# Row gathers planned one transfer at a time and paced against the main matmuls, with the products' sums taken off GPSIMD

A Trainium2 kernel in raw Bass, reviewed for correctness before it was run.

## The reference

~~~python
import numpy as np
import jax
import jax.numpy as jnp
def _softmax(x, axis=-1):
    return jax.nn.softmax(x, axis=axis)
def _gelu(x):
    return jax.nn.gelu(x, approximate=True)
def _silu(x):
    return jax.nn.silu(x)
def _sigmoid(x):
    return jax.nn.sigmoid(x)
def _layernorm(x, axis=-1, eps=1e-05):
    m = jnp.mean(x, axis=axis, keepdims=True)
    v = jnp.var(x, axis=axis, keepdims=True)
    return (x - m) / jnp.sqrt(v + eps)
def _scatter_add(tgt, idx, src, axis=0):
    return tgt.at[idx].add(src)
def _segment_sum(src, seg, n):
    return jax.ops.segment_sum(src, seg, n)
kernel_name = 'mk_dlrm_tower_d1_rec_r8_758a94'
def setup_inputs(seed: int=0):
    np.random.seed(seed)
    _w = jnp.asarray
    def _rec_inputs():
        import jax
        import jax.numpy as jnp
        _tk = jax.random.key(seed)
        dense_ctx = jax.random.normal(jax.random.fold_in(_tk, 190), (2048, 16), jnp.float32)
        ids = jnp.stack([jax.random.randint(jax.random.fold_in(_tk, 200 + f), (2048,), 0, v, jnp.int32) for f, v in enumerate([1000, 1250, 1000, 12500, 12500, 1000, 1000, 1000, 12500, 12500, 1000, 125000, 1250, 125000, 1000, 1250, 1250, 1250, 125000, 12500, 1000, 12500, 1250, 1000, 1000, 12500, 1000, 1000, 1000, 12500, 1000, 1000, 1000, 1000, 1000, 1000, 1000, 1250, 1250, 1000])], axis=1)
        tbl_0 = 0.05 * jax.random.normal(jax.random.fold_in(_tk, 500 + 0), (1000, 64), jnp.float32)
        tbl_1 = 0.05 * jax.random.normal(jax.random.fold_in(_tk, 500 + 1), (1250, 64), jnp.float32)
        tbl_2 = 0.05 * jax.random.normal(jax.random.fold_in(_tk, 500 + 2), (1000, 64), jnp.float32)
        tbl_3 = 0.05 * jax.random.normal(jax.random.fold_in(_tk, 500 + 3), (12500, 64), jnp.float32)
        tbl_4 = 0.05 * jax.random.normal(jax.random.fold_in(_tk, 500 + 4), (12500, 64), jnp.float32)
        tbl_5 = 0.05 * jax.random.normal(jax.random.fold_in(_tk, 500 + 5), (1000, 64), jnp.float32)
        tbl_6 = 0.05 * jax.random.normal(jax.random.fold_in(_tk, 500 + 6), (1000, 64), jnp.float32)
        tbl_7 = 0.05 * jax.random.normal(jax.random.fold_in(_tk, 500 + 7), (1000, 64), jnp.float32)
        tbl_8 = 0.05 * jax.random.normal(jax.random.fold_in(_tk, 500 + 8), (12500, 64), jnp.float32)
        tbl_9 = 0.05 * jax.random.normal(jax.random.fold_in(_tk, 500 + 9), (12500, 64), jnp.float32)
        tbl_10 = 0.05 * jax.random.normal(jax.random.fold_in(_tk, 500 + 10), (1000, 64), jnp.float32)
        tbl_11 = 0.05 * jax.random.normal(jax.random.fold_in(_tk, 500 + 11), (125000, 64), jnp.float32)
        tbl_12 = 0.05 * jax.random.normal(jax.random.fold_in(_tk, 500 + 12), (1250, 64), jnp.float32)
        tbl_13 = 0.05 * jax.random.normal(jax.random.fold_in(_tk, 500 + 13), (125000, 64), jnp.float32)
        tbl_14 = 0.05 * jax.random.normal(jax.random.fold_in(_tk, 500 + 14), (1000, 64), jnp.float32)
        tbl_15 = 0.05 * jax.random.normal(jax.random.fold_in(_tk, 500 + 15), (1250, 64), jnp.float32)
        tbl_16 = 0.05 * jax.random.normal(jax.random.fold_in(_tk, 500 + 16), (1250, 64), jnp.float32)
        tbl_17 = 0.05 * jax.random.normal(jax.random.fold_in(_tk, 500 + 17), (1250, 64), jnp.float32)
        tbl_18 = 0.05 * jax.random.normal(jax.random.fold_in(_tk, 500 + 18), (125000, 64), jnp.float32)
        tbl_19 = 0.05 * jax.random.normal(jax.random.fold_in(_tk, 500 + 19), (12500, 64), jnp.float32)
        tbl_20 = 0.05 * jax.random.normal(jax.random.fold_in(_tk, 500 + 20), (1000, 64), jnp.float32)
        tbl_21 = 0.05 * jax.random.normal(jax.random.fold_in(_tk, 500 + 21), (12500, 64), jnp.float32)
        tbl_22 = 0.05 * jax.random.normal(jax.random.fold_in(_tk, 500 + 22), (1250, 64), jnp.float32)
        tbl_23 = 0.05 * jax.random.normal(jax.random.fold_in(_tk, 500 + 23), (1000, 64), jnp.float32)
        tbl_24 = 0.05 * jax.random.normal(jax.random.fold_in(_tk, 500 + 24), (1000, 64), jnp.float32)
        tbl_25 = 0.05 * jax.random.normal(jax.random.fold_in(_tk, 500 + 25), (12500, 64), jnp.float32)
        tbl_26 = 0.05 * jax.random.normal(jax.random.fold_in(_tk, 500 + 26), (1000, 64), jnp.float32)
        tbl_27 = 0.05 * jax.random.normal(jax.random.fold_in(_tk, 500 + 27), (1000, 64), jnp.float32)
        tbl_28 = 0.05 * jax.random.normal(jax.random.fold_in(_tk, 500 + 28), (1000, 64), jnp.float32)
        tbl_29 = 0.05 * jax.random.normal(jax.random.fold_in(_tk, 500 + 29), (12500, 64), jnp.float32)
        tbl_30 = 0.05 * jax.random.normal(jax.random.fold_in(_tk, 500 + 30), (1000, 64), jnp.float32)
        tbl_31 = 0.05 * jax.random.normal(jax.random.fold_in(_tk, 500 + 31), (1000, 64), jnp.float32)
        tbl_32 = 0.05 * jax.random.normal(jax.random.fold_in(_tk, 500 + 32), (1000, 64), jnp.float32)
        tbl_33 = 0.05 * jax.random.normal(jax.random.fold_in(_tk, 500 + 33), (1000, 64), jnp.float32)
        tbl_34 = 0.05 * jax.random.normal(jax.random.fold_in(_tk, 500 + 34), (1000, 64), jnp.float32)
        tbl_35 = 0.05 * jax.random.normal(jax.random.fold_in(_tk, 500 + 35), (1000, 64), jnp.float32)
        tbl_36 = 0.05 * jax.random.normal(jax.random.fold_in(_tk, 500 + 36), (1000, 64), jnp.float32)
        tbl_37 = 0.05 * jax.random.normal(jax.random.fold_in(_tk, 500 + 37), (1250, 64), jnp.float32)
        tbl_38 = 0.05 * jax.random.normal(jax.random.fold_in(_tk, 500 + 38), (1250, 64), jnp.float32)
        tbl_39 = 0.05 * jax.random.normal(jax.random.fold_in(_tk, 500 + 39), (1000, 64), jnp.float32)
        _rk = jax.random.fold_in(_tk, 7)
        W_top1 = 0.0354441 * jax.random.normal(jax.random.fold_in(_tk, 801), (796, 512), jnp.float32)
        W_top2 = 0.0441942 * jax.random.normal(jax.random.fold_in(_tk, 802), (512, 256), jnp.float32)
        W_top3 = 0.0625 * jax.random.normal(jax.random.fold_in(_tk, 803), (256, 1), jnp.float32)
        b_top1 = jnp.zeros((512,), jnp.float32)
        b_top2 = jnp.zeros((256,), jnp.float32)
        return (dense_ctx, ids, tbl_0, tbl_1, tbl_2, tbl_3, tbl_4, tbl_5, tbl_6, tbl_7, tbl_8, tbl_9, tbl_10, tbl_11, tbl_12, tbl_13, tbl_14, tbl_15, tbl_16, tbl_17, tbl_18, tbl_19, tbl_20, tbl_21, tbl_22, tbl_23, tbl_24, tbl_25, tbl_26, tbl_27, tbl_28, tbl_29, tbl_30, tbl_31, tbl_32, tbl_33, tbl_34, tbl_35, tbl_36, tbl_37, tbl_38, tbl_39, W_top1, b_top1, W_top2, b_top2, W_top3)
    dense_ctx, ids, tbl_0, tbl_1, tbl_2, tbl_3, tbl_4, tbl_5, tbl_6, tbl_7, tbl_8, tbl_9, tbl_10, tbl_11, tbl_12, tbl_13, tbl_14, tbl_15, tbl_16, tbl_17, tbl_18, tbl_19, tbl_20, tbl_21, tbl_22, tbl_23, tbl_24, tbl_25, tbl_26, tbl_27, tbl_28, tbl_29, tbl_30, tbl_31, tbl_32, tbl_33, tbl_34, tbl_35, tbl_36, tbl_37, tbl_38, tbl_39, W_top1, b_top1, W_top2, b_top2, W_top3 = _rec_inputs()
    def _L0_rec_setup():
        import jax, jax.numpy as jnp
        import numpy as np
        def _pair_indices(num_fields):
            i_idx, j_idx = np.triu_indices(num_fields, k=1)
            return (jnp.asarray(i_idx), jnp.asarray(j_idx))
        key = jax.random.key(seed)
        k1, k2 = jax.random.split(key)
        B, F, D = (256, 40, 64)
        P = F * (F - 1) // 2
        x = jax.random.normal(k1, (B, F, D), dtype=jnp.float32)
        W = jax.random.normal(k2, (P, D, D), dtype=jnp.float32) * (1.0 / np.sqrt(D))
        return {'x': x, 'W': W}
    _L0_rec_all = _L0_rec_setup()
    _L0_rec_in = {k: v for k, v in _L0_rec_all.items() if k in ('W',)}
    del _L0_rec_all
    return {'dense_ctx': dense_ctx, 'ids': ids, 'tbl_0': tbl_0, 'tbl_1': tbl_1, 'tbl_2': tbl_2, 'tbl_3': tbl_3, 'tbl_4': tbl_4, 'tbl_5': tbl_5, 'tbl_6': tbl_6, 'tbl_7': tbl_7, 'tbl_8': tbl_8, 'tbl_9': tbl_9, 'tbl_10': tbl_10, 'tbl_11': tbl_11, 'tbl_12': tbl_12, 'tbl_13': tbl_13, 'tbl_14': tbl_14, 'tbl_15': tbl_15, 'tbl_16': tbl_16, 'tbl_17': tbl_17, 'tbl_18': tbl_18, 'tbl_19': tbl_19, 'tbl_20': tbl_20, 'tbl_21': tbl_21, 'tbl_22': tbl_22, 'tbl_23': tbl_23, 'tbl_24': tbl_24, 'tbl_25': tbl_25, 'tbl_26': tbl_26, 'tbl_27': tbl_27, 'tbl_28': tbl_28, 'tbl_29': tbl_29, 'tbl_30': tbl_30, 'tbl_31': tbl_31, 'tbl_32': tbl_32, 'tbl_33': tbl_33, 'tbl_34': tbl_34, 'tbl_35': tbl_35, 'tbl_36': tbl_36, 'tbl_37': tbl_37, 'tbl_38': tbl_38, 'tbl_39': tbl_39, 'W_top1': W_top1, 'b_top1': b_top1, 'W_top2': W_top2, 'b_top2': b_top2, 'W_top3': W_top3, 'L0_rec_W': _L0_rec_in['W']}
def reference(dense_ctx, ids, tbl_0, tbl_1, tbl_2, tbl_3, tbl_4, tbl_5, tbl_6, tbl_7, tbl_8, tbl_9, tbl_10, tbl_11, tbl_12, tbl_13, tbl_14, tbl_15, tbl_16, tbl_17, tbl_18, tbl_19, tbl_20, tbl_21, tbl_22, tbl_23, tbl_24, tbl_25, tbl_26, tbl_27, tbl_28, tbl_29, tbl_30, tbl_31, tbl_32, tbl_33, tbl_34, tbl_35, tbl_36, tbl_37, tbl_38, tbl_39, W_top1, b_top1, W_top2, b_top2, W_top3, L0_rec_W):
    import jax
    import jax.numpy as jnp
    def _L0_rec_ref(x, W):
        import jax, jax.numpy as jnp
        import numpy as np
        def _pair_indices(num_fields):
            i_idx, j_idx = np.triu_indices(num_fields, k=1)
            return (jnp.asarray(i_idx), jnp.asarray(j_idx))
        B, F, D = x.shape
        i_idx, j_idx = _pair_indices(F)
        vi = x[:, i_idx, :]
        vj = x[:, j_idx, :]
        viW = jnp.einsum('bpd,pde->bpe', vi, W)
        out = jnp.einsum('bpe,bpe->bp', viW, vj)
        return out
    e = jnp.stack([tbl_0[ids[:, 0]], tbl_1[ids[:, 1]], tbl_2[ids[:, 2]], tbl_3[ids[:, 3]], tbl_4[ids[:, 4]], tbl_5[ids[:, 5]], tbl_6[ids[:, 6]], tbl_7[ids[:, 7]], tbl_8[ids[:, 8]], tbl_9[ids[:, 9]], tbl_10[ids[:, 10]], tbl_11[ids[:, 11]], tbl_12[ids[:, 12]], tbl_13[ids[:, 13]], tbl_14[ids[:, 14]], tbl_15[ids[:, 15]], tbl_16[ids[:, 16]], tbl_17[ids[:, 17]], tbl_18[ids[:, 18]], tbl_19[ids[:, 19]], tbl_20[ids[:, 20]], tbl_21[ids[:, 21]], tbl_22[ids[:, 22]], tbl_23[ids[:, 23]], tbl_24[ids[:, 24]], tbl_25[ids[:, 25]], tbl_26[ids[:, 26]], tbl_27[ids[:, 27]], tbl_28[ids[:, 28]], tbl_29[ids[:, 29]], tbl_30[ids[:, 30]], tbl_31[ids[:, 31]], tbl_32[ids[:, 32]], tbl_33[ids[:, 33]], tbl_34[ids[:, 34]], tbl_35[ids[:, 35]], tbl_36[ids[:, 36]], tbl_37[ids[:, 37]], tbl_38[ids[:, 38]], tbl_39[ids[:, 39]]], axis=1)
    z = _L0_rec_ref(e, L0_rec_W)
    z = z.reshape(z.shape[0], -1)
    h = jnp.concatenate([z, dense_ctx], axis=1)
    h = jnp.maximum(h @ W_top1 + b_top1, 0.0)
    h = jnp.maximum(h @ W_top2 + b_top2, 0.0)
    y = h @ W_top3
    return y
_drawn_inputs = setup_inputs
def setup_inputs(seed=0):
    import zlib
    import numpy as np
    out = dict(_drawn_inputs(seed))
    spreads = {'b_top1': (0.0, 0.1), 'b_top2': (0.0, 0.1)}
    factors = {}
    for name, (base, spread) in spreads.items():
        noise = np.random.default_rng([zlib.crc32(name.encode()), seed]).standard_normal(out[name].shape)
        drawn = base * np.exp(spread * noise) if base else spread * noise
        out[name] = jnp.asarray(drawn.astype(out[name].dtype))
    for name, factor in factors.items():
        out[name] = (out[name] * factor).astype(out[name].dtype)
    return out
~~~

## The kernel before

This version passed the check below.

Parts that the change does not touch are left out, as marked.

~~~python
from contextlib import ExitStack
import concourse.bass as bass
import numpy as np
from concourse import mybir
ALU = mybir.AluOpType
ACT = mybir.ActivationFunctionType
AX = mybir.AxisListType
F32 = mybir.dt.float32
I32 = mybir.dt.int32
P = 128
FIELDS, DIM = 40, 64
DUOS = FIELDS // 2
QUADS = DUOS // 4
BLOCK = 512
SUBS = BLOCK // P
NB = 4
H1, H2 = 512, 256
M1, M2 = H1 // P, H2 // P
MOVED = [0, 4, 5, 7, 8]
FOLD = 2 * 8
GROUP = 4
HALF = GROUP // 2
X_SLOTS = 24
ROW_SLOTS = 12
WF_SLOTS, WR_SLOTS = 4, 2
U_SLOTS = 3
FPROD_SLOTS = 9
Z_SPARE = 2
RPROD_SLOTS = {'V': 2, 'A': 3, 'P': 2}
HOT = 4
HOT_PARTS = 125
HOT_FIELDS = [2 * (DUOS - 1 - n) + par for n in range(HOT) for par in range(2)]
TABLE_ROWS = {32: 1000, 33: 1000, 34: 1000, 35: 1000, 36: 1000, 37: 1250, 38: 1250, 39: 1000}
HOT_SPLIT = [TABLE_ROWS[f] // HOT_PARTS for f in HOT_FIELDS]
HOT_AT = [DIM * sum(HOT_SPLIT[:i]) for i in range(len(HOT_SPLIT) + 1)]
HOT_STEPS = [(2 * n + par, c) for n in range(HOT) for c in range(max(HOT_SPLIT[2 * n:2 * n + 2]))
             for par in range(2) if c < HOT_SPLIT[2 * n + par]]
HOT_END = [max(i for i, (h, _) in enumerate(HOT_STEPS) if h // 2 == n) + 1 for n in range(HOT)]
HOT_SLOTS = 14
# ... lines 40 to 46 left out
STANDING = standing_units()
CHUNKS_R = [(q, k) for q in range(QUADS) for k in range(MOVED[q])]
MOVING = [("R", c, s) for c in range(len(CHUNKS_R)) for s in range(SUBS)]
NF, NR = len(STANDING), len(MOVING)
NC = len(CHUNKS_R)
GROUPS = NF // GROUP
NT = 2 * NF
Z_TILES = 64
K_GROUPS = Z_TILES // (2 * GROUP)
ZF = -(-NT // Z_TILES)
Z_LAST = NT - Z_TILES * (ZF - 1)
R_PAIRS = NC * FOLD
ZR = -(-R_PAIRS // P)
ZK = ZF + ZR
ZB_SLOTS = ZR + 2
DENSE = 16
DENSE_CHUNK, DENSE_ROW = (ZF - 1, 96) if Z_LAST <= 48 else (ZK - 1, R_PAIRS % P)
# ... lines 64 to 74 left out
def z_place(t):
    k, r = divmod(t, Z_TILES)
    strips = z_strips(k)
    return k, r % strips, 2 * (r // strips)
def tile_pairs(f, half):
    kind, n, k = STANDING[f]
    if kind == "D":
        m = DUOS - 1 - (n - 1 if half == 0 else n)
        pair = (2 * m, 2 * m + 1)
        return (None, pair) if half == 0 else (pair, None)
    i, j = 2 * (DUOS - 1 - n) + half, 2 * (DUOS - 1 - k)
    return (i, j), (i, j + 1)
def moving_pair(c, half, e):
    q, k = CHUNKS_R[c]
    return 2 * (DUOS - 1 - 4 * q - e // 2) + e % 2, 2 * (DUOS - 1 - k) + half
def lay_standing(w):
    out = np.zeros((NF // HALF, P, HALF, P), np.float32)
    for f, (kind, _, _) in enumerate(STANDING):
        for half in range(2):
            for par, pair in enumerate(tile_pairs(f, half)):
                if pair is not None:
                    one = w[pair_index(*pair)]
                    out[f // HALF, half * DIM:(half + 1) * DIM, f % HALF, par * DIM:(par + 1) * DIM] = (
                        one.T if kind == "D" and half == 1 else one)
    return out.reshape(NF // HALF, P, HALF * P)
def lay_moving(w):
    out = np.zeros((NC, P, 8, DIM), np.float32)
    for c in range(NC):
        for half in range(2):
            for e in range(8):
                out[c, half * DIM:(half + 1) * DIM, e] = w[pair_index(*moving_pair(c, half, e))].T
    return out.reshape(NC, P, 8 * DIM)
def lay_mlp(w1, b1, w2, b2, w3):
    lay1 = np.zeros((P, ZK, H1), np.float32)
    for t in range(NT):
        k, strip, r = z_place(t)
        for par, pair in enumerate(tile_pairs(t // 2, t % 2)):
            if pair is not None:
                lay1[32 * strip + r + par, k] = w1[pair_index(*pair)]
    for c in range(NC):
        for a in range(FOLD):
            row = FOLD * c + a
            lay1[row % P, ZF + row // P] = w1[pair_index(*moving_pair(c, a // 8, a % 8))]
    n_pairs = FIELDS * (FIELDS - 1) // 2
    lay1[DENSE_ROW:DENSE_ROW + DENSE, DENSE_CHUNK] = w1[n_pairs:]
    lay2 = w2.reshape(M1, P, H2).transpose(1, 0, 2)
    return np.concatenate([lay1.reshape(P, -1), lay2.reshape(P, -1), b1.reshape(M1, P).T, b2.reshape(M2, P).T,
                           w3.reshape(M2, P).T], axis=1)
T_UNIT, T_SUMS, T_DUO, T_PASS, T_TURN = 0.846, 0.41 * GROUP, 0.44, 0.858, 0.17
T_PROD, T_VSUM, T_PART, T_COPY, T_RELU = 1.131, 1.127, 0.48, 0.58, 0.69
T_GATHER, T_ROWS, T_FOLD = 5.0, 2.5, 3.3
LAG_PE, LAG_DVE, LAG_ACT, LAG_POOL = 0.225, 0.15, 0.09, 0.08
T_FIRST = 4.3
T_HOT, T_BUILD, T_TABLE, T_TABLES = 0.423, 0.35, 5.5, 2.8
LEAD, LEAST, ROWS_LEAD = 4, 2, 3
STALL, GAP = 0.05, 0.2
MLP_GAP, MLP_PACE = 4, 14
AHEAD, BEHIND = 0, 6
A_MOST, P_MOST = 1.5, 2
def tail_of(b):
    return ([("zr", b, c) for c in range(ZR)] + [("l1", b, m) for m in range(M1)] +
            [("l2", b, m) for m in range(M2)] + [("l3", b, 0)])
class Plan:
    def __init__(self):
        self.order, self.pool, self.dve, self.act = [], [], [], []
        self.units, self.owner = [], {}
        self.pe_t, self.dve_t, self.act_t, self.pool_t = 0.0, 0.0, 0.0, T_FIRST
        self.prod_at, self.half_at, self.z_at = [], [], []
        self.rsum_at, self.copied, self.arrived, self.turned_at = {}, {}, {}, []
        self.bank_at = 0.0
        self.outstanding = {"A": [], "V": [], "P": []}
        self.queue = {e: [] for e in "VAP"}
        self.parts = []
        self.gathered, self.built = 2 * HOT, 0
        self.f_units, self.r_units = [], []
        self.rows_of = {}
        self.mode = "main"
        self.steps_at, self.builds_at = [], []
        self.uses_f = {n: max(f for f, (_, m, k) in enumerate(STANDING) if n in (m, k)) for n in range(DUOS)}
        self.uses_r = {n: max([r for r, (_, c, _) in enumerate(MOVING) if CHUNKS_R[c][1] == n], default=-1)
                       for n in range(DUOS)}
        self.quad_r = {q: max([r for r, (_, c, _) in enumerate(MOVING) if CHUNKS_R[c][0] == q], default=-1)
                       for q in range(QUADS)}
    def rows_free(self, v):
        old = v - ROW_SLOTS
        if old < 0:
            return 0.0
        if old < HOT:
            return self.builds_at[-1] if len(self.builds_at) == len(HOT_STEPS) else None
        if old >= len(self.turned_at):
            return None
        b, n = divmod(old, DUOS)
        at = self.turned_at[old]
        r = self.quad_r[n // 4]
        if r >= 0:
            if NR * b + r >= len(self.r_units):
                return None
            at = max(at, self.prod_at[self.r_units[NR * b + r]])
        return at
    def run_pool(self, until):
        while self.pool_t < until:
            v = self.gathered // 2
            free = self.rows_free(v) if v < DUOS * NB else None
            fold = self.queue["P"][0] if self.queue["P"] else None
            fold_at = max(self.pool_t, self.prod_at[fold]) if fold is not None else None
            gather_at = max(self.pool_t, free) if free is not None else None
            hurry = v - len(self.turned_at) < ROWS_LEAD
            if gather_at is not None and (fold is None or gather_at <= fold_at and hurry or gather_at + T_GATHER < fold_at):
                if gather_at >= until:
                    return
                self.pool.append(("gather", v, self.gathered % 2))
                self.pool_t = gather_at + T_GATHER
                self.gathered += 1
                if self.gathered % 2 == 0:
                    self.arrived[v] = self.pool_t + T_ROWS
            elif fold is not None:
                if fold_at >= until:
                    return
                self.fold()
            else:
                return
    def fold(self):
        u = self.queue["P"].pop(0)
        self.pool.append(("sum", u, 0))
        self.pool_t = max(self.pool_t, self.prod_at[u]) + T_FOLD
        self.rsum_at[u] = self.pool_t + LAG_POOL
    def part(self):
        u, j = self.parts.pop(0)
        self.act.append(("part", u, j))
        self.act_t = max(self.act_t, self.prod_at[u]) + T_PART
        if j + 2 == FOLD:
            self.rsum_at[u] = self.act_t + LAG_ACT
    def run_act(self, until):
        while self.parts and max(self.act_t, self.prod_at[self.parts[0][0]]) < until:
            self.part()
    def do_act(self, what, ready, time):
        self.run_act(ready)
        self.act.append(what)
        self.act_t = max(self.act_t, ready) + time
        return self.act_t + LAG_ACT
    def vsum(self):
        u = self.queue["V"].pop(0)
        self.dve.append(("sum", u))
        self.dve_t = max(self.dve_t, self.prod_at[u] - LAG_DVE) + T_VSUM
        self.rsum_at[u] = self.dve_t + LAG_DVE
    def slot_free(self, e):
        mine = [u for u in self.r_units if self.owner[u] == e]
        if len(mine) < RPROD_SLOTS[e]:
            return 0.0
        u = mine[-RPROD_SLOTS[e]]
        if u in self.rsum_at:
            return self.rsum_at[u]
        if e == "A":
            n = sum(w <= u for w, _ in self.parts)
            return max(self.act_t, self.prod_at[u]) + n * T_PART
        if e == "P":
            return max(self.pool_t, self.prod_at[u]) + T_FOLD * (1 + self.queue["P"].index(u))
        return self.dve_t + T_VSUM
    def take(self, u, ready):
        _, kind, n, _ = self.units[u]
        if kind == "R":
            b = self.units[u][0]
            ready = max(ready, *(self.arrived[v] for v in range(DUOS * b + 4 * CHUNKS_R[n][0], DUOS * b + 4 * CHUNKS_R[n][0] + 4)))
            self.owner_of(u, ready)
            e = self.owner[u]
        while self.queue["V"] and max(self.dve_t, self.prod_at[self.queue["V"][0]] - LAG_DVE) + GAP <= ready:
            self.vsum()
        if kind == "R":
            mine = [w for w in self.r_units if self.owner[w] == e]
            if len(mine) >= RPROD_SLOTS[e]:
                old = mine[-RPROD_SLOTS[e]]
                while old not in self.rsum_at:
                    if e == "A":
                        self.part()
                    elif e == "P":
                        self.run_pool(self.pool_t + 0.01) if self.queue["P"][0] != old else self.fold()
                    else:
                        self.vsum()
                ready = max(ready, self.rsum_at[old])
            self.r_units.append(u)
            self.queue[e].append(u)
            if e == "A":
                self.parts += [(u, j) for j in range(0, FOLD, 2)]
        else:
            f = len(self.f_units)
            if f >= FPROD_SLOTS:
                ready = max(ready, self.half_at[(f - FPROD_SLOTS) // HALF])
            self.f_units.append(u)
        self.dve.append(("prod", u))
        self.dve_t = max(self.dve_t, ready) + T_PROD
        self.prod_at.append(self.dve_t + LAG_DVE)
    def owner_of(self, u, ready):
        at = max(ready, self.dve_t)
        lead = self.gathered // 2 - len(self.turned_at)
        idle = self.rows_free(self.gathered // 2) is None if self.gathered // 2 < DUOS * NB else True
        backlog = len(self.parts) * T_PART + max(0.0, self.act_t - at)
        if self.slot_free("A") <= at and backlog <= A_MOST * T_PART * FOLD / 2:
            self.owner[u] = "A"
        elif self.slot_free("P") <= at and len(self.queue["P"]) < P_MOST and (lead >= ROWS_LEAD or idle):
            self.owner[u] = "P"
        else:
            self.owner[u] = "V"
        return self.owner[u]
    def turn_to(self, mode):
        if mode == "main":
            return 0.0
        if self.mode == mode == "sum":
            return 0.0
        return 2 * T_TURN if self.mode == "main" else T_TURN
    def duo_ready(self):
        v = len(self.turned_at)
        if v >= DUOS * NB:
            return None
        if v < HOT:
            return T_TABLE + T_TABLES * 2 * v
        if v not in self.arrived:
            return None
        if v >= X_SLOTS:
            b, n = divmod(v - X_SLOTS, DUOS)
            if NF * b + self.uses_f[n] >= len(self.f_units) or NR * b + self.uses_r[n] >= len(self.r_units):
                return None
        return max(self.arrived[v] + 0.06, self.bank_at)
    def do_duo(self):
        v = len(self.turned_at)
        b, n = divmod(v, DUOS)
        self.order.append(("duo", b, n))
        if v < HOT:
            self.dve.append(("hot", v))
            t = max(self.pe_t, self.bank_at)
            for i in range(HOT_END[v - 1] if v else 0, HOT_END[v]):
                while self.built < min(HOT_END[v] + HOT_SLOTS, len(HOT_STEPS)) and self.built <= i:
                    self.build()
                t = max(t, self.builds_at[i]) + T_HOT
                self.steps_at.append(t + LAG_PE)
            while self.built < min(HOT_END[v] + HOT_SLOTS, len(HOT_STEPS)):
                self.build()
            self.pe_t = t
        else:
            self.pe_t = max(self.pe_t + self.turn_to("turn"), self.duo_ready()) + T_DUO
        self.mode = "main" if v < HOT else "turn"
        self.turned_at.append(self.pe_t + LAG_PE)
        ready = self.turned_at[-1]
        if v >= X_SLOTS:
            old_b, old_n = divmod(v - X_SLOTS, DUOS)
            ready = max(ready, self.prod_at[self.f_units[NF * old_b + self.uses_f[old_n]]])
            if self.uses_r[old_n] >= 0:
                ready = max(ready, self.prod_at[self.r_units[NR * old_b + self.uses_r[old_n]]])
        self.copied[v] = self.bank_at = self.do_act(("copy", ("duo", b, n)), ready, T_COPY)
    def build(self):
        i = self.built
        ready = T_TABLE + T_TABLES * HOT_STEPS[i][0]
        if i >= HOT_SLOTS:
# ... lines 327 to 330 left out
    def do_sums(self, b, g):
        self.order.append(("sum", b, g))
        first = NF * b + GROUP * g
        t = self.pe_t + self.turn_to("sum")
        if g % K_GROUPS == 0 and self.z_at:
            t = max(t, self.z_at[-1])
        for h in range(2):
            t = max(t, self.prod_at[self.f_units[first + HALF * (h + 1) - 1]]) + T_SUMS / 2
            self.half_at.append(t + LAG_PE)
        self.pe_t, self.mode = t, "sum"
        if g % K_GROUPS == K_GROUPS - 1 or g == GROUPS - 1:
            k = g // K_GROUPS
            ready = self.half_at[-1]
            if b and k == Z_SPARE:
                ready = max(ready, self.done["l1", b - 1, M1 - 1])
            self.z_at.append(self.do_act(("z", b, k), ready, T_COPY))
    def step_ready(self, ev):
        what, b, n = ev
        at = self.bank_at
        if what == "zr":
            for u in self.r_units:
                if self.units[u][0] == b and FOLD * self.units[u][2] < P * (n + 1):
                    if u not in self.rsum_at:
                        return None
                    at = max(at, self.rsum_at[u])
        elif what == "l1":
            at = max(at, self.z_at[ZF * (b + 1) - 1]) if len(self.z_at) >= ZF * (b + 1) else None
        return at
    def do_step(self, ev):
        what, b, n = ev
        self.order.append(ev)
        if what == "zr":
            while self.step_ready(ev) is None:
                late = [u for u in self.r_units if u not in self.rsum_at and self.units[u][0] == b]
                e = self.owner[late[0]]
                if e == "A":
                    self.part()
                elif e == "V":
                    self.vsum()
                elif self.queue["P"]:
                    self.fold()
        passes = {"zr": T_DUO / T_PASS, "l1": ZK, "l2": M1, "l3": M2}[what]
        ready = self.step_ready(ev)
        self.pe_t = max(self.pe_t + self.turn_to("turn"), ready) + T_PASS * passes
        self.mode = "turn"
        self.done[ev] = self.pe_t + LAG_PE
        self.bank_at = self.do_act(("copy", ev), self.done[ev], T_COPY if what in ("zr", "l3") else T_RELU)
    def do_unit(self, unit):
        u = len(self.units)
        v = DUOS * unit[0] + (CHUNKS_R[unit[2]][1] if unit[1] == "R" else unit[2])
        t = max(self.pe_t, self.copied[v])
        if u >= U_SLOTS:
            at = self.prod_at[u - U_SLOTS]
            if at > t:
                t = at + 0.1
        self.units.append(unit)
        self.order.append(("unit", unit[0], u))
        self.pe_t, self.mode = t + T_UNIT, "main"
        self.take(u, self.pe_t + LAG_PE)
    def run(self):
        self.done = {}
        sums, mlp, last_step = [], [], -MLP_PACE
        for b in range(NB):
            base, f, r = DUOS * b, 0, 0
            while f < NF or r < NR:
                self.run_pool(self.pe_t)
                self.run_act(self.pe_t)
                u = len(self.units)
                turned = len(self.turned_at)
                need = base + STANDING[min(f, NF - 1)][1]
                ready_f = f < NF and need < turned
                ready_r = r < NR and base + CHUNKS_R[MOVING[r][1]][1] < turned and (
                    self.arrived.get(base + 4 * CHUNKS_R[MOVING[r][1]][0] + 3, 9e9) <= self.pe_t + 1)
                due = (f - 4) * NR / (NF - 8) - r
                relaxed = (self.slot_free("A") <= self.pe_t + T_UNIT and len(self.parts) <= 6) if ready_r else False
                if ready_r and (not ready_f or due >= BEHIND or due > 0 or due > -AHEAD and relaxed):
                    unit = (b, *MOVING[r])
                    if ready_f and 0 < due < BEHIND and not relaxed and len(self.queue["V"]) > 1:
                        unit = (b, *STANDING[f])
                elif ready_f:
                    unit = (b, *STANDING[f])
                else:
                    unit = None
                main_at = max(self.pe_t, self.prod_at[u - U_SLOTS] if u >= U_SLOTS else 0.0)
                stall = main_at - self.pe_t
                if unit:
                    v = base + (CHUNKS_R[unit[2]][1] if unit[1] == "R" else unit[2])
                    stall = max(stall, self.copied[v] - self.pe_t)
                sum_ready = None
                if sums:
# ... lines 421 to 424 left out
                if mlp and turned > need + LEAST:
                    step_at = self.step_ready(mlp[0])
                soon = self.pe_t + max(stall, 0.3)
                must_sum = sums and unit and unit[1] != "R" and (
                    len(self.f_units) + 1 - FPROD_SLOTS >= NF * sums[0][0] + GROUP * sums[0][1])
                must_step = mlp and any(ev[0] in ("zr", "l1") for ev in mlp) and sums and (
                    sums[0][1] >= K_GROUPS * (Z_SPARE + 1) - 1)
                if must_step:
                    what = "step"
                elif must_sum:
                    what = "sum"
                elif unit is None:
                    what = "duo" if duo_at is not None else "sum"
                    if duo_at is not None and sums and sum_ready < duo_at - 1:
                        what = "sum"
                elif turned < base + DUOS + LEAD and duo_at is not None and duo_at <= soon and turned <= need + LEAST and (
                        stall > STALL or turned <= need + 1 and f < NF and base + STANDING[min(f + 3, NF - 1)][1] >= turned):
                    what = "duo"
                elif step_at is not None and u - last_step >= MLP_PACE and step_at <= soon and (stall > 0 or self.mode != "main"):
                    what = "step"
                elif stall > STALL and sums and sum_ready <= soon:
                    what = "sum"
                elif stall > STALL and duo_at is not None and duo_at <= soon and turned <= need + LEAD:
# ... lines 448 to 486 left out
PLAN = Plan().run()
ORDER, POOL, OWNER, ALL = PLAN.order, PLAN.pool, PLAN.owner, PLAN.units
F_UNITS = [u for u, (_, kind, _, _) in enumerate(ALL) if kind != "R"]
R_UNITS = [u for u, (_, kind, _, _) in enumerate(ALL) if kind == "R"]
F_AT = {u: f for f, u in enumerate(F_UNITS)}
R_AT = {u: r for r, u in enumerate(R_UNITS)}
SUMMED = {e: [u for u in R_UNITS if OWNER[u] == e] for e in "VAP"}
SUM_AT = {u: i for e in "VAP" for i, u in enumerate(SUMMED[e])}
TURN_AT = {ev: i for i, ev in enumerate(ev for ev in ORDER if ev[0] in ("duo", "zr", "l1", "l2", "l3"))}
# ... lines 496 to 498 left out
LAST_USE = {(b, n): last_use(b, n) for b in range(NB) for n in range(DUOS)}
def last_rows_use(b, q):
    return max([u for u in R_UNITS if ALL[u][0] == b and CHUNKS_R[ALL[u][2]][0] == q], default=None)
ROWS_USE = {(b, q): last_rows_use(b, q) for b in range(NB) for q in range(QUADS)}
def dlrm_tower(nc, dense_t, ids, first_ids, tables, mlp_w, w_standing, w_moving, out):
    first_tail = TURN_AT["l1", NB - 1, 0]
    with ExitStack() as ctx:
        def sb(name, shape, dt=F32):
            return ctx.enter_context(nc.sbuf_tensor(name, shape, dt))
        def psum(name, shape):
            return ctx.enter_context(nc.psum_tensor(name, shape, F32))
        def sem(name):
            return ctx.enter_context(nc.semaphore(name))
# ... lines 512 to 565 left out
        def rows_turn(v):
            return v // ROW_SLOTS + (v % ROW_SLOTS >= HOT)
        def x_slot(b, n):
            return (DUOS * b + n) % X_SLOTS
        def z_slot(b, k):
            return (ZF * b + k) % (ZF + Z_SPARE) if k < ZF else k + Z_SPARE
        def zb_chunk(b, c):
            k, column = divmod(FOLD * c, P)
            return ZR * b + k, column
        def zb_free(engine, u):
            b, _, c, _ = ALL[u]
            k, _ = zb_chunk(b, c)
            if k >= ZB_SLOTS:
                engine.wait_ge(turned, TURN_AT["zr", *divmod(k - ZB_SLOTS, ZR)] + 1)
        def sums_at(u, first, count):
            b, _, c, s = ALL[u]
# ... lines 582 to 588 left out
        def _(sp):
            sp.dma_start(ids_all[:], ids).then_inc(ids_in, 16)
            def load_standing(c):
                if c >= WF_SLOTS:
                    sp.wait_ge(mains_done, F_UNITS[HALF * (c - WF_SLOTS + 1) - 1] + 1)
                sp.dma_start(wf_ring[:, c % WF_SLOTS, :],
                             w_standing[c % (NF // HALF)]).then_inc(wf_in[c % WF_SLOTS], 16)
            def load_moving(c):
                if c >= WR_SLOTS:
                    sp.wait_ge(mains_done, R_UNITS[SUBS * (c - WR_SLOTS + 1) - 1] + 1)
                sp.dma_start(wr_ring[:, c % WR_SLOTS, :], w_moving[c % NC]).then_inc(wr_in[c % WR_SLOTS], 16)
            for c in range(WF_SLOTS):
                load_standing(c)
            for c in range(min(WR_SLOTS, NC)):
                load_moving(c)
            for u, (b, kind, _, _) in enumerate(ALL):
                if kind == "R" and R_AT[u] % SUBS == SUBS - 1:
                    if R_AT[u] // SUBS + WR_SLOTS < NC * NB:
                        load_moving(R_AT[u] // SUBS + WR_SLOTS)
                elif kind != "R" and F_AT[u] % HALF == HALF - 1:
                    if F_AT[u] // HALF + WF_SLOTS < NF // HALF * NB:
                        load_standing(F_AT[u] // HALF + WF_SLOTS)
                if kind != "R" and F_AT[u] == 2 * GROUP:
                    sp.wait_ge(turned, TURN_AT["duo", 0, HOT - 1] + 1)
                    sp.dma_start(mlp_sb[:], mlp_w).then_inc(mlp_in, 16)
        @block.gpsimd
        def _(pool):
            nc.gpsimd.memset(ident[:], 0.0).then_inc(ident_zero, 1)
            pool.wait_ge(ident_zero, 1)
            nc.gpsimd.affine_select(out=ident[:], in_=ident[:], compare_op=ALU.not_equal, fill=1.0,
                                    base=0, pattern=[[-1, P]], channel_multiplier=1).then_inc(ident_done, 1)
            for i, split in enumerate(sorted(set(HOT_SPLIT))):
                nc.gpsimd.iota(row_of[:, i, 0:split], pattern=[[1, split]], base=0, channel_multiplier=split,
                               allow_small_or_imprecise_dtypes=True).then_inc(rows_known, 1)
            def gather(v, par):
                b, n = divmod(v, DUOS)
                if ROW_SLOTS <= v < ROW_SLOTS + HOT and par == 0:
                    pool.wait_ge(hot_built, len(HOT_STEPS))
                    pool.sem_inc(rows_free, 1)
                elif v >= ROW_SLOTS and par == 0:
                    old_b, old_n = divmod(v - ROW_SLOTS, DUOS)
                    pool.wait_ge(turned, TURN_AT["duo", old_b, old_n] + 1)
                    if ROWS_USE[old_b, old_n // 4] is not None:
                        pool.wait_ge(prods_done, ROWS_USE[old_b, old_n // 4] + 1)
                    pool.sem_inc(rows_free, 1)
                f = 2 * (DUOS - 1 - n) + par
                for s in range(SUBS):
                    nc.gpsimd.indirect_dma_start(
                        rows[:, v % ROW_SLOTS, s, par * DIM:(par + 1) * DIM], None, tables[f],
                        bass.IndirectOffsetOnAxis(ap=ids_all[:, SUBS * b + s, f:f + 1], axis=0),
                    ).then_inc(rows_in[v % ROW_SLOTS], 16)
            def sum_over_d(u):
                i = SUM_AT[u]
                of = products_of(u).rearrange("p h (e d) -> p (h e) d", d=DIM)
                pool.wait_ge(prods_done, u + 1)
                width, step = DIM // 2, 0
                while width > 1:
                    if step:
                        pool.wait_ge(fold_step, 5 * i + step)
                    nc.gpsimd.tensor_tensor(of[:, :, 0:width], of[:, :, 0:width], of[:, :, width:2 * width],
                                            ALU.add).then_inc(fold_step, 1)
                    width, step = width // 2, step + 1
                pool.wait_ge(fold_step, 5 * i + step)
                zb_free(pool, u)
                nc.gpsimd.tensor_tensor(sums_at(u, 0, FOLD).rearrange("p (a o) -> p a o", o=1),
                                        of[:, :, 0:1], of[:, :, 1:2], ALU.add).then_inc(r_sums["P"], 1)
            pool.wait_ge(ids_in, 16)
            for what, a, par in POOL:
                if what == "gather":
                    gather(a, par)
                else:
                    sum_over_d(a)
        @block.tensor
        def _(pe):
            def bank_for(ev, use):
                if use > first_tail:
                    return u_ps[:, use - first_tail - 1, :]
                if use:
                    pe.wait_ge(turn_read, use)
                return turn_ps
            def duo(b, n):
                ev = ("duo", b, n)
                bank = bank_for(ev, TURN_AT[ev])
                v = DUOS * b + n
                if v < HOT:
                    for i in range(HOT_END[v - 1] if v else 0, HOT_END[v]):
                        h, c = HOT_STEPS[i]
                        if c == 0:
                            pe.wait_ge(hot_in[h], 2 * 16)
                        pe.wait_ge(hot_built, i + 1)
                        at = HOT_AT[h] + DIM * c
                        op = pe.matmul(bank[h % 2 * DIM:(h % 2 + 1) * DIM, :], tables_sb[:, at:at + DIM],
                                       hot[0:HOT_PARTS, i % HOT_SLOTS, :], start=(c == 0),
                                       stop=(c == HOT_SPLIT[h] - 1))
                        op.then_inc(turned if i + 1 == HOT_END[v] else hot_used, 1)
                    return
                pe.wait_ge(rows_in[v % ROW_SLOTS], 2 * 16 * SUBS * rows_turn(v))
                for s in range(SUBS):
                    op = pe.transpose(bank[:, s * P:(s + 1) * P], rows[:, v % ROW_SLOTS, s, :], ident[:])
                op.then_inc(turned, 1)
            copied = set()
            def unit(b, u):
                _, kind, n, k = ALL[u]
                of = CHUNKS_R[n][1] if kind == "R" else n
                if (b, of) not in copied:
                    pe.wait_ge(turn_read, TURN_AT["duo", b, of] + 1)
                    copied.add((b, of))
                if kind == "R":
                    c = R_AT[u] // SUBS
                    if k == 0:
                        pe.wait_ge(wr_in[c % WR_SLOTS], 16 * (c // WR_SLOTS + 1))
# ... lines 700 to 707 left out
                for half in range(2):
                    on = slice(half * DIM, (half + 1) * DIM)
                    if kind == "R":
                        op = pe.matmul(u_ps[:, bank + half, :], x[on, x_slot(b, of), k * P:(k + 1) * P],
                                       wr_ring[on, c % WR_SLOTS, :], start=True, stop=True)
                    else:
                        m = n - 1 if kind == "D" and half == 0 else n
                        op = pe.matmul(u_ps[:, bank + half, :],
                                       wf_ring[on, c % WF_SLOTS, f % HALF * P:(f % HALF + 1) * P],
                                       x[on, x_slot(b, m), :], start=True, stop=True)
                op.then_inc(mains_done, 1)
            def sums(b, g):
                for t in range(2 * GROUP * g, 2 * GROUP * (g + 1)):
# ... lines 721 to 734 left out
            def turn_z(b, c):
# ... lines 736 to 738 left out
                for e in "VAP":
                    before = [u for u in SUMMED[e] if ALL[u][0] < b or (ALL[u][0] == b and FOLD * ALL[u][2] < P * (c + 1))]
                    if before:
                        pe.wait_ge(r_sums[e], len(before))
                for s in range(SUBS):
                    op = pe.transpose(bank[0:columns, s * P:(s + 1) * P], zb[:, (ZR * b + c) % ZB_SLOTS, s, 0:columns], ident[:])
# ... lines 745 to 794 left out
        def _(dve):
            nc.vector.memset(ones[:], 0.0).then_inc(ones_zero, 1)
            dve.wait_ge(ones_zero, 1)
            nc.vector.memset(ones[0:DIM, 30:31], 1.0)
            nc.vector.memset(ones[DIM:P, 31:32], 1.0).then_inc(ones_done, 1)
            landed = set()
            def build(i):
# ... lines 802 to 804 left out
                if i >= HOT_SLOTS:
# ... lines 806 to 808 left out
                    else:
                        dve.wait_ge(hot_used, old + 1 - sum(end <= old for end in HOT_END))
                split = sorted(set(HOT_SPLIT)).index(HOT_SPLIT[h])
                nc.vector.tensor_scalar(hot[0:HOT_PARTS, i % HOT_SLOTS, :], hot_ids[h][0:HOT_PARTS, :],
                                        row_of[0:HOT_PARTS, split, c:c + 1], None,
                                        ALU.is_equal).then_inc(hot_built, 1)
            dve.wait_ge(rows_known, len(set(HOT_SPLIT)))
            built = 0
            def products(u):
                b, kind, n, k = ALL[u]
                dve.wait_ge(mains_done, u + 1)
                bank = 2 * (u % U_SLOTS)
                if kind == "R":
# ... lines 822 to 826 left out
                    if (b, CHUNKS_R[n][0]) not in landed:
                        for slot in range(first, first + 4):
                            turn = rows_turn(DUOS * b + 4 * CHUNKS_R[n][0])
                            dve.wait_ge(rows_in[slot], 2 * 16 * SUBS * turn)
                        landed.add((b, CHUNKS_R[n][0]))
                    by = rows[:, first:first + 4, k, :].rearrange("p (o a) d -> p o a d", o=1)
# ... lines 833 to 862 left out
        def _(act):
# ... lines 864 to 870 left out
            def duo(b, n):
                bank = bank_of(("duo", b, n))
                v = DUOS * b + n
                if v >= X_SLOTS:
                    act.wait_ge(prods_done, LAST_USE[divmod(v - X_SLOTS, DUOS)] + 1)
                nc.scalar.copy(x[:, v % X_SLOTS, :], bank[:, :]).then_inc(turn_read, 1)
                if v == HOT - 1:
# ... lines 878 to 918 left out
            for h, f in enumerate(HOT_FIELDS):
# ... lines 920 to 922 left out
                act.dma_start(tables_sb[:, at:at + DIM * HOT_SPLIT[h]],
                              tables[f].rearrange("(p r) d -> p (r d)", p=HOT_PARTS)).then_inc(hot_in[h], 16)
            for what, *which in PLAN.act:
                if what == "part":
# ... lines 927 to 929 left out
                else:
# ... lines 931 to 935 left out
                    else:
                        layer(ev)
            act.wait_ge(y_out, 16 * NB)
def kernel(**inputs):
    import concourse.bacc as bacc
# ... lines 941 to 943 left out
    def dram(name, a):
        arrays[name] = np.ascontiguousarray(a)
        return nc.dram_tensor(name, a.shape, mybir.dt.from_np(arrays[name].dtype), kind="ExternalInput").ap()
# ... lines 947 to 957 left out
    out = nc.dram_tensor("out_y", (batch, 1), F32, kind="ExternalOutput").ap()
# ... lines 959 to 962 left out
~~~

## The change

The planner now schedules each indirect row gather separately, eight per duo, instead of in two lots of four. When the rows are far enough ahead, a gather is held back until a planned number of main matmul units has finished, so descriptor generation is spread evenly over the run. `P_MOST = 0` leaves GPSIMD with gathers only, and the sums of the moving products go to the Vector and Scalar engines. The arithmetic and the data layouts are meant to stay as they were.

~~~diff
--- before.py
+++ after.py
@@ -121,17 +121,18 @@
     return np.concatenate([lay1.reshape(P, -1), lay2.reshape(P, -1), b1.reshape(M1, P).T, b2.reshape(M2, P).T,
                            w3.reshape(M2, P).T], axis=1)
 T_UNIT, T_SUMS, T_DUO, T_PASS, T_TURN = 0.846, 0.41 * GROUP, 0.44, 0.858, 0.17
 T_PROD, T_VSUM, T_PART, T_COPY, T_RELU = 1.131, 1.127, 0.48, 0.58, 0.69
-T_GATHER, T_ROWS, T_FOLD = 5.0, 2.5, 3.3
+T_GATHER, T_ROWS, T_FOLD = 1.25, 2.5, 3.3
+T_PACE, AHEAD_OF = 1.7, 1.0
 LAG_PE, LAG_DVE, LAG_ACT, LAG_POOL = 0.225, 0.15, 0.09, 0.08
 T_FIRST = 4.3
 T_HOT, T_BUILD, T_TABLE, T_TABLES = 0.423, 0.35, 5.5, 2.8
 LEAD, LEAST, ROWS_LEAD = 4, 2, 3
 STALL, GAP = 0.05, 0.2
 MLP_GAP, MLP_PACE = 4, 14
 AHEAD, BEHIND = 0, 6
-A_MOST, P_MOST = 1.5, 2
+A_MOST, P_MOST = 1.5, 0
 def tail_of(b):
     return ([("zr", b, c) for c in range(ZR)] + [("l1", b, m) for m in range(M1)] +
             [("l2", b, m) for m in range(M2)] + [("l3", b, 0)])
 class Plan:
@@ -144,9 +145,10 @@
         self.bank_at = 0.0
         self.outstanding = {"A": [], "V": [], "P": []}
         self.queue = {e: [] for e in "VAP"}
         self.parts = []
-        self.gathered, self.built = 2 * HOT, 0
+        self.gathered, self.built = 2 * SUBS * HOT, 0
+        self.gather_at, self.main_at, self.paced = 0.0, [], 0
         self.f_units, self.r_units = [], []
         self.rows_of = {}
         self.mode = "main"
         self.steps_at, self.builds_at = [], []
@@ -172,21 +174,27 @@
             at = max(at, self.prod_at[self.r_units[NR * b + r]])
         return at
     def run_pool(self, until):
         while self.pool_t < until:
-            v = self.gathered // 2
+            v, part = divmod(self.gathered, 2 * SUBS)
             free = self.rows_free(v) if v < DUOS * NB else None
             fold = self.queue["P"][0] if self.queue["P"] else None
             fold_at = max(self.pool_t, self.prod_at[fold]) if fold is not None else None
-            gather_at = max(self.pool_t, free) if free is not None else None
             hurry = v - len(self.turned_at) < ROWS_LEAD
-            if gather_at is not None and (fold is None or gather_at <= fold_at and hurry or gather_at + T_GATHER < fold_at):
+            gather_at = None
+            if free is not None:
+                gather_at = max(self.pool_t, free, self.gather_at + (T_GATHER if hurry else T_PACE))
+            if gather_at is not None and (fold is None or gather_at <= fold_at and hurry or
+                                          gather_at + T_GATHER < fold_at or gather_at <= fold_at):
                 if gather_at >= until:
                     return
-                self.pool.append(("gather", v, self.gathered % 2))
+                after = 0 if hurry else sum(at <= gather_at - AHEAD_OF for at in self.main_at)
+                self.pool.append(("gather", v, part, after if after > self.paced else 0))
+                self.paced = max(self.paced, after)
+                self.gather_at = gather_at
                 self.pool_t = gather_at + T_GATHER
                 self.gathered += 1
-                if self.gathered % 2 == 0:
+                if part == 2 * SUBS - 1:
                     self.arrived[v] = self.pool_t + T_ROWS
             elif fold is not None:
                 if fold_at >= until:
                     return
@@ -194,9 +202,9 @@
             else:
                 return
     def fold(self):
         u = self.queue["P"].pop(0)
-        self.pool.append(("sum", u, 0))
+        self.pool.append(("sum", u, 0, 0))
         self.pool_t = max(self.pool_t, self.prod_at[u]) + T_FOLD
         self.rsum_at[u] = self.pool_t + LAG_POOL
     def part(self):
         u, j = self.parts.pop(0)
@@ -264,10 +272,11 @@
         self.dve_t = max(self.dve_t, ready) + T_PROD
         self.prod_at.append(self.dve_t + LAG_DVE)
     def owner_of(self, u, ready):
         at = max(ready, self.dve_t)
-        lead = self.gathered // 2 - len(self.turned_at)
-        idle = self.rows_free(self.gathered // 2) is None if self.gathered // 2 < DUOS * NB else True
+        v = self.gathered // (2 * SUBS)
+        lead = v - len(self.turned_at)
+        idle = self.rows_free(v) is None if v < DUOS * NB else True
         backlog = len(self.parts) * T_PART + max(0.0, self.act_t - at)
         if self.slot_free("A") <= at and backlog <= A_MOST * T_PART * FOLD / 2:
             self.owner[u] = "A"
         elif self.slot_free("P") <= at and len(self.queue["P"]) < P_MOST and (lead >= ROWS_LEAD or idle):
@@ -385,8 +394,9 @@
                 t = at + 0.1
         self.units.append(unit)
         self.order.append(("unit", unit[0], u))
         self.pe_t, self.mode = t + T_UNIT, "main"
+        self.main_at.append(self.pe_t)
         self.take(u, self.pe_t + LAG_PE)
     def run(self):
         self.done = {}
         sums, mlp, last_step = [], [], -MLP_PACE
@@ -619,25 +629,27 @@
                                     base=0, pattern=[[-1, P]], channel_multiplier=1).then_inc(ident_done, 1)
             for i, split in enumerate(sorted(set(HOT_SPLIT))):
                 nc.gpsimd.iota(row_of[:, i, 0:split], pattern=[[1, split]], base=0, channel_multiplier=split,
                                allow_small_or_imprecise_dtypes=True).then_inc(rows_known, 1)
-            def gather(v, par):
+            def gather(v, part, after):
                 b, n = divmod(v, DUOS)
-                if ROW_SLOTS <= v < ROW_SLOTS + HOT and par == 0:
+                par, s = divmod(part, SUBS)
+                if ROW_SLOTS <= v < ROW_SLOTS + HOT and part == 0:
                     pool.wait_ge(hot_built, len(HOT_STEPS))
                     pool.sem_inc(rows_free, 1)
-                elif v >= ROW_SLOTS and par == 0:
+                elif v >= ROW_SLOTS and part == 0:
                     old_b, old_n = divmod(v - ROW_SLOTS, DUOS)
                     pool.wait_ge(turned, TURN_AT["duo", old_b, old_n] + 1)
                     if ROWS_USE[old_b, old_n // 4] is not None:
                         pool.wait_ge(prods_done, ROWS_USE[old_b, old_n // 4] + 1)
                     pool.sem_inc(rows_free, 1)
+                if after:
+                    pool.wait_ge(mains_done, after)
                 f = 2 * (DUOS - 1 - n) + par
-                for s in range(SUBS):
-                    nc.gpsimd.indirect_dma_start(
-                        rows[:, v % ROW_SLOTS, s, par * DIM:(par + 1) * DIM], None, tables[f],
-                        bass.IndirectOffsetOnAxis(ap=ids_all[:, SUBS * b + s, f:f + 1], axis=0),
-                    ).then_inc(rows_in[v % ROW_SLOTS], 16)
+                nc.gpsimd.indirect_dma_start(
+                    rows[:, v % ROW_SLOTS, s, par * DIM:(par + 1) * DIM], None, tables[f],
+                    bass.IndirectOffsetOnAxis(ap=ids_all[:, SUBS * b + s, f:f + 1], axis=0),
+                ).then_inc(rows_in[v % ROW_SLOTS], 16)
             def sum_over_d(u):
                 i = SUM_AT[u]
                 of = products_of(u).rearrange("p h (e d) -> p (h e) d", d=DIM)
                 pool.wait_ge(prods_done, u + 1)
@@ -652,11 +664,11 @@
                 zb_free(pool, u)
                 nc.gpsimd.tensor_tensor(sums_at(u, 0, FOLD).rearrange("p (a o) -> p a o", o=1),
                                         of[:, :, 0:1], of[:, :, 1:2], ALU.add).then_inc(r_sums["P"], 1)
             pool.wait_ge(ids_in, 16)
-            for what, a, par in POOL:
+            for what, a, part, after in POOL:
                 if what == "gather":
-                    gather(a, par)
+                    gather(a, part, after)
                 else:
                     sum_over_d(a)
         @block.tensor
         def _(pe):
~~~

## The check

The check is the build for the chip, then a run in the instruction-level simulator with its race detector on. The run must end, and the outputs must be finite and agree with the reference within bounds. The ways it can end:

A. it passes
B. a data race: two accesses to the same memory (SBUF, PSUM or DRAM) that nothing orders, a PSUM bank conflict among them
C. a semaphore race: a wait that different increments can meet, or an increment or clear that is not ordered with a wait and can change what the wait sees
D. deadlock or hang: instructions wait on each other for ever, whether the build finds the cycle, the simulator stops, or the run times out
E. NaN or inf turns up in an output or on the way
F. wrong values: finite, but they differ from the reference by more than the check allows
G. a read of memory that was never written or still holds another tile's data, or an access out of bounds
H. the build refuses the kernel: no space, an operand or instruction that the hardware rules do not allow, or a check of the builder such as low-precision accumulation
I. the chip stops the program with an error

## The review, before the run

**Deadlock through the new wait (highest risk).** `pool.wait_ge(mains_done, after)` makes GPSIMD wait on TensorE, and TensorE waits on GPSIMD through `rows_in`.
- `after` counts entries of `main_at`, which `do_unit` appends in the same call that appends the unit to `order`. When a gather is planned, those mains are therefore already in the PE stream.
- Each such main needs only duos already turned. `duo_ready` returns None for a non-hot duo while `v not in self.arrived`, and `arrived[v]` is set only at `part == 2 * SUBS - 1`. All eight gathers of that duo are thus already in `pool`.
- Moving units read `self.arrived[v]` for four duos in `take`, under the same rule.
- Following creation order, the new wait always points backwards, so it closes no cycle. A wrong time estimate costs time only.

**Planner progress.** With `queue["P"]` always empty, `run_pool` either appends a gather or returns. The pace term can hold `gather_at` until 1.7 after the previous gather. A duo that PE lacks has `v - len(self.turned_at) < ROWS_LEAD`, so it takes the hurry branch, where `gather_at + T_GATHER` equals `pool_t`. The part of `run` that is left out could call `run_pool` with a small step, but the urgent case still advances.

**Counts on `rows_in`.** `divmod(part, SUBS)` gives par 0..1 and s 0..3, the same eight transfers in the same order. That is 8 × 16 = 128 per slot and turn, which matches `2 * 16 * SUBS * rows_turn(v)`. The start `2 * SUBS * HOT` = 32 gives v = 4, part 0. Slots 4..11 are in turn 1 for v = 4..11, slots 0..3 for v = 12..15, and v = 16 begins turn 2. Waits are for full totals. The next turn starts only after the earlier readers, so two turns cannot mix on one semaphore. This meets the Trainium skill's rule in "DMA: Bandwidth & Descriptors" that only the full count means the data has landed.

**Reuse of row slots.** The waits on `hot_built`, `turned` and `prods_done`, and the increment of `rows_free`, stand at `part == 0`. The queue is in order and parts of one v are consecutive, so the other seven gathers come after them. That protects both the PE transposes and the Vector reads, as before.

**Nothing summed on GPSIMD.** `len(self.queue["P"]) < P_MOST` is never true at 0, so `SUMMED["P"]` is empty. `turn_z` guards with `if before:`, so no wait on `r_sums["P"]` is emitted. `slot_free("P")` returns 0.0 on an empty list. The fallback is "V", whose slots `take` drains with `vsum`. No gather relied on the waits inside `sum_over_d`, since each carries its own.

**Semaphore races.** `mains_done` is raised only by TensorE, in order. SP and Vector already wait on it, so one more waiter adds no ambiguity.

**`zb` ring (least trust).** `zb_free` is not modelled in the visible planner, and sum order has changed. `R_PAIRS` = 24 × 16 = 384, so ZR = 3 and there are 5 slots. The tight case is batch b+1 at c ≥ 16 (r ≥ 64), which needs `("zr", b, 0)` turned first. With 104 standing and 96 moving units per batch, r = 64 comes near unit 130. By the `MLP_PACE` line, a step is allowed from 14 units after `last_step` when `turned > need + LEAST`, it is ready soon, and there is a stall or the mode is not "main". That holds at a batch start with up to four duos ahead, and on a rough count again by about unit 80 even when gathers lag. `must_step` forces the rest before group 23, which also protects `done["l1", b - 1, M1 - 1]`.

**Other checks.**
- Tuples: both `pool.append` sites give four fields, and the visible `POOL` loop unpacks four.
- Banks: after `first_tail` there remain l1 1..3, l2 0..1 and l3, six uses for six `u_ps` banks.
- SP: the `wf_ring` and `wr_ring` loads follow `ALL` and wait only on earlier mains, whatever the order; the load of `mlp_w` waits on `turned` for the last hot duo.
- Numerics: the sums stay in fp32, and only their order of addition changes.
- Bounds and uninitialised reads: the destination slices and the index columns of `ids_all` are unchanged.

Chances: A 0.85, B 0.02, C 0.02, D 0.06, E 0.005, F 0.02, G 0.01, H 0.01, I 0.005.

Forecast: A

## The result

The version passed the check. It also gave the right result on a Trainium2 chip.

## Which parts matter

Each of these was run through the same check:

- the change without its part at lines 634 to 658 (from `f = 2 * (DUOS - 1 - n) + par`) of the kernel before: was refused by the build ("ValueError: too many values to unpack (expected 3) /   line 970, in kernel: dlrm_tower(nc, dense_t, ids, first_ids, tables, mlp_w, w_standing, w_moving, out) /   line 624, in dlrm_tower: @block.gpsimd")

## Why

**The new wait on the mains.** In code order the holder comes first. `do_unit` appends the unit to `order` and then runs `self.main_at.append(self.pe_t)`. A later `run_pool` call counts only entries already in `main_at`, in `after = 0 if hurry else sum(at <= gather_at - AHEAD_OF for at in self.main_at)`. It then appends a gather that carries this count when it is above `self.paced` and 0 otherwise, and for a count above 0 GPSIMD executes `pool.wait_ge(mains_done, after)`.

TensorE's waits on GPSIMD also point back in the same order. A non-hot duo is turned only once `arrived[v]` exists, and that is set at `part == 2 * SUBS - 1`, when all eight gathers of the duo are already in `pool`. A moving unit likewise reads `self.arrived[v]` for its four duos in `take`. Each wait between the two engines therefore points back to something planned earlier, so these waits by themselves close no cycle, whatever the time constants say.

A slip here would be a count that runs past the mains planned so far. GPSIMD could then stand before a gather, waiting for a main that stands in `order` after a duo needing that very gather, and neither would move (not run).

**Completion counts.** `divmod(part, SUBS)` yields par 0..1 and s 0..3, which is eight transfers and 8 × 16 = 128 increments per slot and turn. TensorE waits for `2 * 16 * SUBS * rows_turn(v)`, the same 128 per turn. The Trainium skill's page "DMA: Bandwidth & Descriptors" says only the full count shows that the data has landed, and the wait is for the full count.

The start value had to change with the unit. `2 * SUBS * HOT` = 32 gives duo 4, part 0. With the old `2 * HOT` = 8 the new divisor gives duo 1. Hot duos 1 to 3 would then be gathered into slots 1 to 3, and the wait of duo 13 for 128 would be met by duo 1's transfers. Stale rows could then be transposed (not run).

**Reuse of row slots.** The waits on `hot_built`, `turned` and `prods_done` sit under `part == 0`. The seven other gathers of the duo follow in the same GPSIMD program, so the guard covers them as well.

**Nothing summed on GPSIMD.** With `P_MOST = 0`, `len(self.queue["P"]) < P_MOST` is never true, so no moving unit gets owner "P". `turn_z` guards its wait with `if before:`, so nobody waits for sums that never come. `take` makes room by calling `vsum` or `part` before it reuses a product slot.

**What the partial run decides.** Without the part from `f = 2 * (DUOS - 1 - n) + par` to the `POOL` loop, the build stops with "too many values to unpack (expected 3)". The plan entries now have four fields while the old loop `for what, a, par in POOL:` takes three. This shows that the planner's tuple and the emitting loop must change together. That build never reached the old `for s in range(SUBS)` loop, which would have issued four transfers for each of eight plan entries.

**What stays open.** No run separates the pacing from `P_MOST = 0`, and none shows how close the `zb` ring comes to waiting under the new plan. Parts of the planner are left out, so the order of the `zr` steps against the sums rests on the pass itself.

## On a chip

The version also gave the right result on a Trainium2 chip, so correctness is confirmed there for the run reported. Whether `T_GATHER` and `T_PACE` match the chip's real gather times is shown by nothing here; by the code, a wrong estimate in them moves waits and reorders work but does not remove the waits that guard the row slots.

## The review in hindsight

The forecast was right. The deciding step was following creation order: mains counted in `after` are already in the PE stream, and the non-hot duos they need have all eight gathers already in `pool`, so the new wait always points backwards. The count of 128 per slot and turn and the start at duo 4, part 0, settled the `rows_in` waits with numbers. The tuple check also covered the one coupling that the partial run exposed.

The weak step is the `zb` ring. "on a rough count again by about unit 80 even when gathers lag" is an estimate of what the planner will emit, not a count from the plan. The review marked this as the place of least trust, and the pass bears the conclusion out without proving the estimate. The planner lines that would settle it are partly left out.

## What to carry to other kernels

When a generated schedule gains a cross-engine wait, check that the awaited count covers only work already emitted, and that this work's own waits also point backwards in emission order. When the unit of a plan entry is made smaller, recheck together the start offset, the divisor, the guard that runs once per group, the completion total and every place that unpacks the entry. In the partial run, changing the entry's shape without its consumer stopped the build.
